# A change to a kernel

A Trainium2 kernel in raw Bass. Each change is traced through the code before it is run; then its result is given, and at the end why.

## The inputs

From the reference program:

~~~python
kernel_name = 'mk_xattn_seq_d2_seqx_r4_8b6be6'
~~~

The reference program's inputs, by name, type and shape:

~~~text
x: float32 [2, 512, 512]
ctx_1024: float32 [2, 1024, 256]
pos_1xS: int32 [1, 512]
mask_BxS_ik0: int32 [2, 512]
L0_xattn_ln_in_w: float32 [512]
L0_xattn_ln_post_attn_w: float32 [512]
L0_xattn_ln_post_cross_w: float32 [512]
L0_xattn_v_qkv: float32 [512, 1536]
L0_xattn_l_qkv: float32 [512, 1536]
L0_xattn_v_dense: float32 [512, 512]
L0_xattn_l_dense: float32 [512, 512]
L0_xattn_cq_w: float32 [512, 256]
L0_xattn_ckv_w: float32 [256, 512]
L0_xattn_cdense_w: float32 [256, 512]
L0_xattn_v_gate: float32 [512, 1376]
L0_xattn_v_up: float32 [512, 1376]
L0_xattn_v_down: float32 [1376, 512]
L0_xattn_l_gate: float32 [512, 1376]
L0_xattn_l_up: float32 [512, 1376]
L0_xattn_l_down: float32 [1376, 512]
L1_xattn_W_mem: float32 [512, 256]
L1_xattn_W_gate: float32 [512, 1024]
L1_xattn_b_gate: float32 [512]
L1_xattn_norm_w: float32 [512]
~~~

## The kernel

This version passes the check below. Parts that the changes do not touch are left out, as marked.

~~~python
import numpy as np
import concourse.bass as bass
from concourse import mybir
from contextlib import ExitStack
F32 = mybir.dt.float32
F32R = mybir.dt.float32r
BF16 = mybir.dt.bfloat16
I32 = mybir.dt.int32
U32 = mybir.dt.uint32
ALU = mybir.AluOpType
ACT = mybir.ActivationFunctionType
AX = mybir.AxisListType.X
P = 128
B, L, H = 2, 512, 512
T = B * L // P
TB = L // P
KH = H // P
NH = 16
HD = H // NH
C = 256
KC = C // P
CHD = C // NH
M = 1024
MT = M // P
# ... lines 25 to 27 left out
PAIRS = NH // 2
# ... lines 29 to 49 left out
def rotary_table():
    inv = (1.0 / np.float32(10000.0) ** (np.arange(0, HD, 2, dtype=np.float32) / np.float32(HD))).astype(np.float32)
# ... lines 52 to 89 left out
        def at(what, since, arg=0):
# ... lines 91 to 114 left out
def xattn_kernel(nc, x, ctx_in, pos, tt, ln_in_w, ln_attn_w, ln_cross_w, v_qkv, l_qkv, v_dense, l_dense,
# ... lines 116 to 124 left out
    def scratch(name, shape, dt=F32):
        return nc.dram_tensor(name, shape, dt, kind="Internal").ap()
# ... lines 127 to 129 left out
    cq_scr = scratch("cq_scr", [NH, 2, CHD, B * L])
    ck_scr = scratch("ck_scr", [NH, 2, CHD, B * M])
    cv_scr = scratch("cv_scr", [B * M, NH * 32], F32)
    ctx = ExitStack()
    with ctx:
        def sem(name):
            return ctx.enter_context(nc.semaphore(name))
        base = (nc.sbuf_base + 31) // 32 * 32
        place = [base]
        def sb_at(name, shape, dt, offset):
            return nc.alloc_sbuf_tensor_at(name, shape, dt, offset=offset)
# ... lines 141 to 154 left out
        ident = keep("ident", [P, P], F32)
# ... lines 156 to 158 left out
        rot_at = place[0]
# ... lines 160 to 170 left out
        inv_den = keep("inv_den", [P, 2, TB, 2], F32)
# ... lines 172 to 176 left out
        KB = 1024
# ... lines 178 to 187 left out
        ctx_tile = sb_at("ctx_tile", [P, B * MT, C], F32, area_b)
# ... lines 189 to 203 left out
        ckv_hi = sb_at("ckv_hi", [P, KC, 2 * C], F32R, area_f)
        ckv_lo = sb_at("ckv_lo", [P, KC, 2 * C], F32R, area_f + 4 * KB)
        ckv_raw = sb_at("ckv_raw", [P, KC, 2 * C], F32, area_c)
# ... lines 207 to 210 left out
        q_stacks, k_stacks, v_stacks = {}, {}, {}
        v_at = [area_c, area_c + 2 * KB, area_c + 4 * KB, area_c + 6 * KB, area_f, area_f + 2 * KB]
        for kind in ("self", "cross"):
            q_stacks[kind] = [sb_at(f"q_{kind}{s}", [P, 2, L], F32R, area_a + 8 * s * KB) for s in range(SLOTS)]
            k_stacks[kind] = [sb_at(f"k_{kind}{s}", [P, 2, L], F32R, area_a + (8 * s + 4) * KB) for s in range(SLOTS)]
            v_stacks[kind] = [sb_at(f"v_{kind}{s}", [P, 512], F32, v_at[s]) for s in range(SLOTS)]
# ... lines 217 to 223 stand in the diff
        cheads_out = sb_at("cheads_out", [P, TB, C], F32, area_c + 8 * KB)
        cq_raw = sb_at("cq_raw", [P, KH, C], F32, area_e)
        cq_hi = sb_at("cq_hi", [P, KH, C], F32R, area_e + 4 * KB)
        cq_lo = sb_at("cq_lo", [P, KH, C], F32R, area_e + 8 * KB)
        cd_raw = sb_at("cd_raw", [P, KC, H], F32, area_e + 12 * KB)
        cd_hi = sb_at("cd_hi", [P, KC, H], F32R, area_f + 4 * KB)
        cd_lo = sb_at("cd_lo", [P, KC, H], F32R, area_c + 12 * KB)
        pv_out = xs
# ... lines 232 to 246 left out
        wm_raw = sb_at("wm_raw", [P, KH, C], F32, area_f)
# ... lines 248 to 258 left out
        mc_hi = mem_at("mc_hi", [P, MT, C], F32R)
        mc_lo = mem_at("mc_lo", [P, MT, C], F32R)
        mc_raw = mem_at("mc_raw", [P, MT, C], F32)
        wm_hi = mem_at("wm_hi", [P, KH, C], F32R)
        wm_lo = mem_at("wm_lo", [P, KH, C], F32R)
# ... lines 264 to 272 left out
        am = mem_at("am", [P, C], F32, mem2)
# ... lines 274 to 281 left out
        banks += [pair[:, i, :] for pair in banks[PR0:PR1 + 1] for i in range(2)]
# ... lines 283 to 309 left out
        def free(ins, product):
            ins.then_inc(bank_freed[filled_as[product][0]], 1)
# ... lines 312 to 333 left out
        small_w_ready = sem("small_w_ready")
# ... lines 335 to 339 left out
        xs_done = sem("xs_done")
        by_sin_done = sem("by_sin_done")
        rotated = sem("rotated")
        stack_in = [sem(f"stack_in{i}") for i in range(SLOTS)]
        rows_in = [sem(f"rows_in{i}") for i in range(SLOTS)]
        parts_done = sem("parts_done")
# ... lines 346 to 352 stand in the diff
        hid_done = sem("hid_done")
        ring_ready = sem("ring_ready")
        others_filled = sem("others_filled")
        others_silu_done = sem("others_silu_done")
        others_hid_done = sem("others_hid_done")
        others_hi_done = sem("others_hi_done")
# ... lines 359 to 361 left out
        pool_chain = sem("pool_chain")
# ... lines 363 to 389 left out
        for kind, dmas, row_dmas in (("self", 7, 1), ("cross", 9, 2)):
            for u in range(UNITS):
                s = (u + (FIRST_FREE if kind == "cross" else 0)) % SLOTS
                slot_of[(kind, u)] = (s, slot_uses[s])
                slot_uses[s] += 1
                stack_loads[s] += 16 * dmas
                stack_full[(kind, u)] = stack_loads[s]
                row_loads[s] += 16 * row_dmas
                rows_full[(kind, u)] = row_loads[s]
# ... lines 399 to 523 left out
        for i, at in enumerate((2, 3)):
# ... lines 525 to 539 left out
        for at in range(13, 16):
# ... lines 541 to 545 left out
        def cross_prob(u, m, h):
            n = (u * CSTEPS + m) * 2 + h
            i, n = divmod(n % 16, 8)
            return cprobs[0][:, n, :] if i == 0 else cprobs[1 + n // 4][:, n % 4, :]
# ... lines 550 to 555 left out
        def keep_busy(pe, acc, n, width=L):
# ... lines 557 to 568 left out
        def _(pe):
# ... lines 570 to 582 left out
            for what, u in EARLY:
# ... lines 584 to 619 left out
                else:
                    acc = claim(pe, ("cv", u), (H0, H1, H2)[u % 3])
                    for v in range(2):
                        for k in range(KC):
                            cols = slice((2 * u + v) * P, (2 * u + v + 1) * P)
# ... lines 625 to 627 left out
            def turn_rotated(c, t):
                m = ROTATED.index((c, t))
                if m == 0:
                    acc = claim(pe, ("rotT", c, t), (W0, W1)[m % 2])
                    keep_busy(pe, acc, 8, 3 * P)
                    pe.wait_ge(rotated, m + 1)
                else:
                    pe.wait_ge(rotated, m + 1)
# ... lines 636 to 675 left out
            def attend_self():
                claim(pe, ("self", "T", 0, 0, 1), H2)
                for todo in self_steps:
                    for what, u, r in todo:
# ... lines 680 to 683 left out
                        qs, ks, vs = q_stacks["self"][slot], k_stacks["self"][slot], v_stacks["self"][slot]
# ... lines 685 to 714 left out
                        elif what == "values":
                            product = ("self", "PV", u)
# ... lines 717 to 722 left out
                            for j in range(2):
                                mm = pe.matmul(acc[j * 64:(j + 1) * 64, r * P:L],
                                               vs[:, (2 * r + j) * 64:(2 * r + j + 1) * 64],
# ... lines 726 to 730 left out
                        elif what == "turn_back":
                            wait_emptied(pe, ("self", "PV", u))
                            product = ("self", "PVT", u)
                            acc = claim(pe, product, work_bank())
                            for i in range(TB):
                                mm = pe.transpose(acc[:, i * P:(i + 1) * P], pv_out[:, u % 2, i * P:(i + 1) * P], ident[:, :])
# ... lines 737 to 739 left out
            def turn_rows(kind, u, place_):
                pe.wait_ge(parts_done, u + 1 + (0 if kind == "self" else UNITS))
                product = (kind, "max_rows", u)
                acc = claim(pe, product, place_)
                parts = max_parts[:, u % 2, :, :, :].rearrange("p a j i -> p (a j i)")
                mm = pe.transpose(acc[0:4 * TB, 0:P], parts.bitcast(F32), ident[:, :])
                fill_done(mm, product)
            def turn_heads(kind, b, src, nk, next_bank):
                pe.wait_ge(heads_done, (b + 1) * PAIRS + (0 if kind == "self" else UNITS))
                for i in range(TB):
                    product = (kind, "ctxT", b, i)
                    acc = claim(pe, product, next_bank())
                    for k in range(nk):
                        mm = pe.transpose(acc[:, k * P:(k + 1) * P], src[:, i, k * P:(k + 1) * P], ident[:, :])
# ... lines 754 to 758 left out
            def between(what, u, r):
# ... lines 760 to 765 left out
                elif what == "cq":
                    b, m = u
                    product = ("cqT", b, m)
                    if r == 0:
# ... lines 770 to 773 left out
                        pe.wait_ge(small_w_ready, 1)
                        for t in range((b + 1) * TB - 2, (b + 1) * TB):
                            wait_emptied(pe, ("actT", "cross", t))
                    mm = three(pe, banks[CQ_PLACES[b][m]][:, :], both(cq_hi, cq_lo, slice(None), r, slice(m * P, (m + 1) * P)),
                               both(actT_hi, actT_lo, slice(None), r, slice(b * L, (b + 1) * L)), r == 0, r == KH - 1)
# ... lines 779 to 783 left out
            def attend_cross():
                for todo in cross_steps:
                    for what, u, r in todo:
                        if what == "busy":
# ... lines 788 to 794 left out
                            else:
                                if ("cross", "PV", 0) not in filled_as:
                                    claim(pe, ("cross", "PV", 0), A0)
# ... lines 798 to 802 left out
                        qs, ks, vs = q_stacks["cross"][slot], k_stacks["cross"][slot], v_stacks["cross"][slot]
# ... lines 804 to 825 left out
                            turn_rows("cross", u, turn_bank())
                        elif what == "values":
                            product = ("cross", "PV", u)
                            if r == 0 and product not in filled_as:
                                claim(pe, product, A0)
                            acc = banks[A0]
# ... lines 832 to 843 stand in the diff
                                fill_done(mm, product)
                        elif what == "turn_back":
                            product = ("cross", "PVT", u)
                            acc = claim(pe, product, turn_bank())
# ... lines 848 to 856 stand in the diff
            attend_self()
            wait_weights(pe, "dense")
# ... lines 859 to 865 stand in the diff
                if n < T:
                    wait_emptied(pe, ("cross", "ctxT", n // TB, n % TB))
                    acc = claim(pe, ("cdense", n), (A0, A1)[n % 2])
                    for k in range(KC):
                        mm = three(pe, acc[:, :], both(actT_hi, actT_lo, slice(None), k, slice(n * P, (n + 1) * P)),
                                   both(cd_hi, cd_lo, slice(None), k, slice(None)), k == 0, k == KC - 1)
# ... lines 872 to 874 left out
            def block_product(q):
# ... lines 876 to 884 left out
                for g in range(2):
                    dst = acc[0:w, g, 0:n] if e == 0 else acc[0:w, g, 0:n].rearrange("p (b n) -> p b n", b=B)
                    for k in range(KH):
                        c0 = (2 * k + g) * FS[f] + i * P
                        mm = three(pe, dst, both(ff_hi[s], ff_lo[s], slice(None), slice(c0, c0 + w)),
                                   (tokens(actT_hi, e, k, b), tokens(actT_lo, e, k, b)), k == 0, k == KH - 1)
                fill_done(mm, product)
            def down(cut, t):
# ... lines 893 to 900 left out
                for i, q in enumerate(qs):
                    w, (hi, lo), cols = block_rows(q), ring_at(q), slice(at * P, (at + 1) * P)
                    mm = three(pe, acc[:, :], (hi[:, cols], lo[:, cols]),
# ... lines 904 to 906 left out
            def others(f):
# ... lines 908 to 913 left out
                for pair in OTHERS:
                    for i in range(nb):
# ... lines 916 to 918 left out
                        for g in range(2):
                            dst = banks[W0][0:w, g * 2 * P:(g + 1) * 2 * P].rearrange("p (b n) -> p b n", b=B)
                            for k in range(KH):
                                c0 = (2 * k + g) * FS[f] + i * P
                                mm = three(pe, dst, both(ff_hi[s], ff_lo[s], slice(None), slice(c0, c0 + w)),
                                           (pair_tokens(actT_hi, k, *pair), pair_tokens(actT_lo, k, *pair)), k == 0, k == KH - 1)
# ... lines 925 to 927 left out
                    for at in range(2):
                        if d:
                            pe.wait_ge(others_added, d)
                        cols = slice(at * P, (at + 1) * P)
                        for i in range(nb):
                            w = min(P, FS[f] - i * P)
                            mm = three(pe, banks[W1][:, :], (other_hi[0:w, i, cols], other_lo[0:w, i, cols]),
# ... lines 935 to 939 left out
            def turn_weight(g):
# ... lines 941 to 945 left out
                for d in range(KH):
                    mm = pe.transpose(acc[:, d * P:(d + 1) * P], src[:, d, k * P:(k + 1) * P], ident[:, :])
# ... lines 948 to 958 left out
            def turn_context_pair(b, g):
# ... lines 960 to 963 left out
                for k in range(KC):
                    for u in range(2):
                        mm = pe.transpose(acc[:, (2 * k + u) * P:(2 * k + u + 1) * P],
                                          mc_raw[:, 2 * g + u, k * P:(k + 1) * P], ident[:, :])
                fill_done(mm, product)
            for what, u, i in PREP:
# ... lines 970 to 973 left out
                elif what == "hsT":
                    wait_emptied(pe, ("down", 1 if u in LAST else 0, len(FS) - 1, u))
                    acc = claim(pe, ("hsT", u), (W0, W1)[u % 2])
                    for k in range(KH):
                        mm = pe.transpose(acc[:, k * P:(k + 1) * P], hs[:, u, k * P:(k + 1) * P], ident[:, :])
# ... lines 979 to 1002 left out
            for n in range(T + 2):
# ... lines 1004 to 1051 left out
                if 1 <= n <= T:
# ... lines 1053 to 1059 left out
                    for m in range(MT):
                        if m % 4 == 0:
                            wait_emptied(pe, ("attnT", t, m // 4))
                        mm = three(pe, acc[:, 0:C], both(attnT_hi, attnT_lo, slice(None), m, slice(None)),
                                   both(mc_hi, mc_lo, slice(None), m, slice(None)), m == 0, m == MT - 1)
# ... lines 1065 to 1069 left out
        def _(act):
            def hi_part(product, dst, src_of):
                acc = wait_filled(act, product)
                hi_no[product] = len(hi_no) + 1
                act.activation(dst, src_of(acc), ACT.Copy).then_inc(hi_done, 1)
# ... lines 1075 to 1093 left out
            def copy_high(cut, i=None):
                s = cut_at[cut][0]
                for hi, lo, raw in weight_pieces(cut)[slice(None) if i is None else slice(i, i + 1)]:
                    act.activation(hi, raw, ACT.Copy).then_inc(high_copied[s], 1)
# ... lines 1098 to 1107 left out
            act.activation(ckv_hi[:, :, :], ckv_raw[:, :, :], ACT.Copy).then_inc(ckv_hi_done, 1)
            squares("in", 0, None)
            squares("in", 1, None)
            for what, u in EARLY:
                if what == "ctxT":
                    cols = slice(2 * u * P, 2 * (u + 1) * P)
                    hi_part(("ctxT", u), ctxT_hi[:, :, cols], lambda a: a[:, :].rearrange("p (k t) -> p k t", k=KC))
# ... lines 1115 to 1133 left out
            def evict(c, t):
                acc = wait_filled(act, ("qkv", c, t, 0))
                if c == "v":
# ... lines 1137 to 1140 left out
                    dst, src = v_tile[:, t % 2, :, 0:HD], acc[:, :].rearrange("p (h d) -> p h d", h=NH)
                else:
                    m = ROTATED.index((c, t))
                    if m >= 2:
                        act.wait_ge(by_sin_done, m - 1)
                        act.wait_ge(rotated, m - 1)
                    dst, src = mixed[:, m % 2, :], acc[:, :]
                free(act.activation(dst, src, ACT.Copy, scale=is_l[:, t:t + 1]), ("qkv", c, t, 0))
# ... lines 1149 to 1166 left out
            def rows_of_maxima(kind, u):
                acc = wait_filled(act, (kind, "max_rows", u))
                v = u + (0 if kind == "self" else UNITS)
                if v == 0:
                    act.wait_ge(rotated, 2 * T)
                if v >= 1:
                    act.wait_ge(rows_in[slot_of[key(v - 1)][0]], rows_full[key(v - 1)])
                free(act.activation(rows_out[0:4 * TB, :], acc[0:4 * TB, 0:P], ACT.Copy), (kind, "max_rows", u))
                if kind == "cross":
                    return
                wait_emptied(act, (kind, "max_rows", u))
                slot = slot_of[(kind, u)][0]
                act.dma_start(raw32(q_stacks[kind][slot][ONES:ONES + 2, :, :]),
                              raw32(rows_out[0:4 * TB, :])).then_inc(rows_in[slot], 16)
            def take_values(kind, u):
# ... lines 1182 to 1188 stand in the diff
                    for what, u, r in todo:
                        if what == "rot":
                            staged_hi(("rotT", *ROTATED[u - 2]))
                        elif what == "max_rows":
                            rows_of_maxima("self", u)
                        elif what == "probs":
                            n = u * TB + r
                            if n >= 4:
                                lu, lr = divmod(n - 4, TB)
                                if lr == 3:
                                    wait_filled(act, ("self", "PV", lu))
                                else:
                                    act.wait_ge(values_done, 3 * lu + lr + 1)
                            for j in range(2):
                                acc = wait_filled(act, ("self", "T", u, r, j))
                                free(act.activation(probs[:, n % 4, j, r * P:L], acc[:, r * P:L], ACT.Exp, scale=scale),
# ... lines 1205 to 1217 left out
            def load_first_ff(part):
# ... lines 1219 to 1221 left out
                if which < 2:
                    ks_ = slice(half * KH // 2, (half + 1) * KH // 2)
                    dst = ff_raw[0][:, 0:a].rearrange("p (k g n) -> p k g n", k=KH, g=2)[:, ks_, which, :]
                    src = (gate_w, up_w)[which][0].rearrange("(k p) n -> p k n", p=P)[:, ks_, 0:fw]
                else:
                    rows_ = (slice(0, 2 * P), slice(2 * P, fw))[half]
                    cols = slice(a + (0, 2 * H)[half], a + (2 * H, fw // P * H)[half])
                    dst = ff_raw[0][:, cols].rearrange("p (k n) -> p k n", n=H)
                    src = down_w[0][rows_, :].rearrange("(k p) n -> p k n", p=P)
                act.dma_start(dst, src).then_inc(raw_in[0], 16)
            def attend_cross():
                scale = 1.0 / np.sqrt(CHD)
                for todo in cross_steps:
                    for what, u, r in todo:
# ... lines 1236 to 1238 left out
                        elif what == "probs":
                            m, h = r
                            c = m // 2
                            if h == 0:
                                if u >= 1 and c < TB - 1:
                                    act.wait_ge(quads_done, (TB - 1) * (u - 1) + c + 1)
                                elif u >= 1:
                                    wait_filled(act, ("cross", "PV", u - 1))
                            acc = wait_filled(act, ("cross", "T", u, m, h))
                            free(act.activation(cross_prob(u, m, h), acc[:, :], ACT.Exp, scale=scale),
                                 ("cross", "T", u, m, h))
                            if (m, h) == (1, 1) and 2 <= u < 8:
                                if u == 2:
                                    act.wait_ge(small_w_ready, 2)
# ... lines 1253 to 1269 left out
            def next_piece(nxt, i):
                c = ff_cuts.index(nxt)
                if i == 0:
                    act.wait_ge(raw_in[cut_at[nxt][0]], raw_count[nxt])
                    if c == 1:
                        wait_filled(act, ("cross", "PV", UNITS - 1))
# ... lines 1276 to 1282 left out
            def others(f):
# ... lines 1284 to 1286 left out
                for pair in OTHERS:
                    for i in range(nb):
# ... lines 1289 to 1295 left out
                        act.activation(other_hi[0:w, i, :], other_hid[0:w, :], ACT.Copy).then_inc(others_hi_done, 1)
                    d += 2
                act.wait_ge(others_down, d)
            def weight_hi(g):
                dst = wmT_hi[:, g, :] if g < KC else wgT_hi[:, g - KC, :]
                hi_part(("wT", g), dst, lambda a: a[:, :])
            for what, q in FF_ORDER:
# ... lines 1303 to 1319 left out
                act.activation(ring_at(q)[0], hid_t[0:w, q % 2, 0:n], ACT.Copy).then_inc(hi_done, 1)
# ... lines 1321 to 1323 left out
            act.activation(wm_hi[:, :, :], wm_raw[:, :, :], ACT.Copy).then_inc(wm_hi_done, 1)
            def turned_context(b, g):
                cols = slice((b * MT + 2 * g) * P, (b * MT + 2 * g + 2) * P)
# ... lines 1327 to 1339 left out
            def context_hi(b):
# ... lines 1341 to 1343 left out
                act.activation(mc_hi[:, :, :], mc_raw[:, :, :], ACT.Copy).then_inc(mc_hi_done, 1)
# ... lines 1345 to 1373 left out
        def _(dve):
            chain = [0]
            def link(ins):
                chain[0] += 1
                ins.then_inc(dve_chain, 1)
                dve.wait_ge(dve_chain, chain[0])
# ... lines 1380 to 1388 left out
            def act_lo(product, t, n=KH):
                cols = slice(t * P, (t + 1) * P)
                lo_part(product, actT_lo[:, 0:n, cols], actT_hi[:, 0:n, cols], lambda a: tiles(a, n))
            def normed(stage, t):
# ... lines 1393 to 1396 left out
                dve.scalar_tensor_tensor(out=xs[:, t % 2, :], in0=hs[:, t, :],
                                         scalar=rstd[:, NORMS.index(stage), t:t + 1], in1=w_row[:, :],
                                         op0=ALU.mult, op1=ALU.mult).then_inc(xs_done, 1)
# ... lines 1400 to 1403 left out
            dve.tensor_tensor(mask_rows[:, 0, :], mask_rows[:, 0, :], mask_rows[:, 1, :], ALU.mult).then_inc(mask_rows_done, 1)
# ... lines 1405 to 1408 left out
            for what, u in EARLY:
                if what == "ctxT":
                    cols = slice(2 * u * P, 2 * (u + 1) * P)
                    lo_part(("ctxT", u), ctxT_lo[:, :, cols], ctxT_hi[:, :, cols],
                            lambda a: a[:, :].rearrange("p (k t) -> p k t", k=KC))
                elif what == "masks":
                    acc = wait_filled(dve, ("masks",))
                    link(dve.tensor_copy(is_v[:, :], acc[:, 0:T]))
                    dve.tensor_scalar(is_l[:, :], is_v[:, :], -1.0, 1.0, ALU.mult, ALU.add).then_inc(masks_ready, 1)
                    dve.wait_ge(masks_ready, 1)
                    ins = dve.tensor_copy(pos_i[:, :], acc[:, T:T + TB])
# ... lines 1420 to 1451 left out
            def add_expert(product, t, e):
                acc = wait_filled(dve, product)
                def add():
                    free(dve.scalar_tensor_tensor(out=hs[:, t, :], in0=acc[:, :], scalar=masks[e][:, t:t + 1],
                                                  in1=hs[:, t, :], op0=ALU.mult, op1=ALU.add), product)
                if e == 0:
                    add()
                else:
                    with dve.If(vision[t] > 0):
                        add()
# ... lines 1462 to 1468 left out
            for c, t in SEQ:
# ... lines 1470 to 1474 left out
                dst = v_tile[:, t % 2, :, 0:HD] if c == "v" else mixed[:, m % 2, :]
                src = acc[:, :].rearrange("p (h d) -> p h d", h=NH) if c == "v" else acc[:, :]
                with dve.If(vision[t] > 0):
                    ins = dve.scalar_tensor_tensor(out=dst, in0=src, scalar=masks[1][:, t:t + 1], in1=dst,
                                                   op0=ALU.mult, op1=ALU.add)
                    free(ins, ("qkv", c, t, 1))
# ... lines 1481 to 1492 left out
                link(dve.tensor_tensor(by_cos[:, m % 2, :].rearrange("p (a d) -> p a d", d=HD // 2), heads,
                                       rot[:, t % TB, 0:HD // 2].unsqueeze(1).to_broadcast([P, 2 * NH, HD // 2]), ALU.mult))
                dve.wait_ge(by_sin_done, m + 1)
                dve.tensor_tensor(by_cos[:, m % 2, :], by_cos[:, m % 2, :], by_sin[:, m % 2, :], ALU.add).then_inc(rotated, 1)
# ... lines 1497 to 1500 left out
            def parts_of_maxima(kind, u):
                v = u + (0 if kind == "self" else UNITS)
# ... lines 1503 to 1505 left out
                link(dve.tensor_copy(max_parts[:, u % 2, 0, :, :], row_max[:, u % 2, :, :]))
                dve.tensor_tensor(max_parts[:, u % 2, 1, :, :], row_max[:, u % 2, :, :],
                                  max_parts[:, u % 2, 0, :, :].bitcast(F32), ALU.subtract).then_inc(parts_done, 1)
            def attend_self():
                for todo in self_steps:
                    for what, u, r in todo:
                        if what == "rot":
                            staged_lo(("rotT", *ROTATED[u - 2]))
                        elif what == "scores":
                            for n in (2 * r, 2 * r + 1):
# ... lines 1516 to 1521 left out
                                free(dve.tensor_tensor_reduce(out=acc[:, 0:width], in0=acc[:, 0:width],
                                                              in1=hide[:, L - width:L], scale=-1.0, scalar=-NEG,
                                                              op0=ALU.add, op1=ALU.min,
# ... lines 1525 to 1529 left out
                        elif what == "turn_back":
                            acc = wait_filled(dve, ("self", "PVT", u))
                            pair = u % PAIRS
# ... lines 1533 to 1535 left out
                            v4 = acc[:, :].rearrange("p (i j d) -> p i j d", i=TB, j=2)
                            link(dve.reciprocal(inv_den[:, u % 2, :, :], v4[:, :, :, HD]))
                            dst = heads_out[:, :, 2 * pair * HD:(2 * pair + 2) * HD].rearrange("p i (j d) -> p i j d", j=2)
                            ins = dve.tensor_tensor(dst, v4[:, :, :, 0:HD],
                                                    inv_den[:, u % 2, :, :].unsqueeze(3).to_broadcast([P, TB, 2, HD]), ALU.mult)
                            ins.then_inc(heads_done, 1)
                            dve.wait_ge(heads_done, u + 1)
# ... lines 1543 to 1558 left out
            def attend_cross():
                for todo in cross_steps:
                    for what, u, r in todo:
                        between(what, u, r)
                        if what == "scores":
# ... lines 1564 to 1568 left out
                            free(dve.tensor_reduce(row_max[:, u % 2, j, i:i + 1], acc[:, :, :].rearrange("p a b -> p (a b)"),
                                                   AX, ALU.max, negate=True), product)
                        elif what == "max_parts":
                            for i in (TB - 2, TB - 1):
                                wait_emptied(dve, ("cross", "S", u, 1, i))
                            parts_of_maxima("cross", u)
                        elif what == "turn_back":
                            acc = wait_filled(dve, ("cross", "PVT", u))
                            pair = u % PAIRS
# ... lines 1578 to 1589 stand in the diff
                            for i in range(TB):
                                act_lo(("cross", "ctxT", u, i), u * TB + i, KC)
            dve.wait_ge(consts_ready, 5)
            attend_self()
            dve.wait_ge(w_row_in, 32)
            for todo in MIDDLE:
                for item in todo:
# ... lines 1597 to 1599 left out
            for n in range(T + 3):
                if n < T:
                    acc = wait_filled(dve, ("cdense", n))
                    free(dve.tensor_tensor(hs[:, n, :], acc[:, :], hs[:, n, :], ALU.add), ("cdense", n))
# ... lines 1604 to 1610 left out
            def others(f):
# ... lines 1612 to 1614 left out
                for pair in OTHERS:
                    for i in range(nb):
# ... lines 1617 to 1620 left out
                        dve.tensor_tensor(other_hid[0:w, :], banks[W0][0:w, 2 * P:4 * P], other_silu[0:w, :], ALU.mult)\
# ... lines 1622 to 1626 left out
                    for t in pair:
                        d += 1
                        dve.wait_ge(others_down, d)
                        dve.scalar_tensor_tensor(out=hs[:, t, :], in0=banks[W1][:, :], scalar=is_v[:, t:t + 1],
                                                 in1=hs[:, t, :], op0=ALU.mult, op1=ALU.add).then_inc(others_added, 1)
# ... lines 1632 to 1640 left out
            for what, q in FF_ORDER:
                if what == "down":
# ... lines 1643 to 1645 left out
                    free(dve.scalar_tensor_tensor(out=hs[:, t, :], in0=acc[:, :], scalar=masks[e][:, t:t + 1],
                                                  in1=hs[:, t, :], op0=ALU.mult, op1=ALU.add), product)
# ... lines 1648 to 1665 left out
                free(dve.tensor_tensor(hid_t[0:w, q % 2, 0:n], acc[0:w, 1, 0:n], silu_t[0:w, q % 2, 0:n], ALU.mult), ("block", q))
# ... lines 1667 to 1674 left out
            def turned_context(b, g):
                cols = slice((b * MT + 2 * g) * P, (b * MT + 2 * g + 2) * P)
                lo_part(("mcT", b, g), mcT_lo[:, :, cols], mcT_hi[:, :, cols],
                        lambda a: a[:, :].rearrange("p (k t) -> p k t", k=KC))
            for what, u, i in PREP:
# ... lines 1680 to 1687 left out
                elif i == KH - 1:
                    b, m = u
                    cols = slice(b * L, (b + 1) * L)
                    lo_part(("qm", b, m), qm_lo[:, m, cols], qm_hi[:, m, cols], lambda a: a[:, 0, :])
# ... lines 1692 to 1696 left out
            for n in range(T + 3):
                if 2 <= n < T + 2:
                    lo_part(("amT", n - 2), amT_lo[:, :, :], amT_hi[:, :, :], lambda a: tiles(a, KC))
                if n < T:
                    acc = wait_filled(dve, ("ms", n))
                    link(dve.tensor_reduce(row_max[:, n % 2, 0, 0:1], acc[:, :, :].rearrange("p a b -> p (a b)"), AX,
                                           ALU.max, negate=True))
                    dve.tensor_scalar(den[:, 0, n:n + 1], row_max[:, n % 2, 0, 0:1], float(1.0 / np.sqrt(H)), None, ALU.mult)\
# ... lines 1705 to 1709 left out
                if n >= 3:
                    t = n - 3
                    dve.wait_ge(rstd_done, 3 * T + t + 1)
                    dve.scalar_tensor_tensor(out=xs[:, t % 2, :], in0=xs[:, t % 2, :], scalar=rstd[:, 3, t:t + 1],
                                             in1=w_row[:, :], op0=ALU.mult, op1=ALU.mult).then_inc(row_done, 1)
                if 2 <= n < T + 2:
# ... lines 1716 to 1719 left out
                    ins = dve.tensor_tensor(stage0[:, :], acc[:, :], bias_row[:, :], ALU.add)
# ... lines 1721 to 1725 left out
                    ins = dve.scalar_tensor_tensor(out=stage0[:, :], in0=stage1[:, :], scalar=1.0,
                                                   in1=acc[:, :], op0=ALU.add, op1=ALU.mult)
                    free(ins, ("mctx", t))
# ... lines 1729 to 1731 left out
                    dve.scalar_tensor_tensor(out=xs[:, t % 2, :], in0=stage0[:, :], scalar=0.5,
                                             in1=hs[:, t, :], op0=ALU.mult, op1=ALU.add).then_inc(fused_done, 1)
# ... lines 1734 to 1736 left out
                if 1 <= n <= T:
                    t = n - 1
                    acc = wait_filled(dve, ("am", t))
                    link(dve.reciprocal(inv_den[:, t % 2, 0, 0:1], den[:, 1, t:t + 1]))
                    if t >= 1:
                        wait_filled(dve, ("amT", t - 1))
                    ins = dve.tensor_scalar(am[:, :], acc[:, 0:C], inv_den[:, t % 2, 0, 0:1], None, ALU.mult)
                    free(ins, ("am", t))
# ... lines 1745 to 1752 left out
        def _(pool):
            chain = [0]
            def link(ins):
                chain[0] += 1
                ins.then_inc(pool_chain, 1)
                pool.wait_ge(pool_chain, chain[0])
            pool.memset(tt_next[:, :], 0).then_inc(next_zeroed, 1)
            link(pool.memset(ident[:, :], 0.0))
            pool.affine_select(out=ident[:, :], in_=ident[:, :], compare_op=ALU.not_equal, fill=1.0, base=0,
# ... lines 1762 to 1764 left out
            pool.memset(cv_tile[:, :, :, CHD:2 * CHD], 1.0).then_inc(consts_ready, 1)
            def split(hi, lo, raw, ready):
                link(pool.tensor_copy(hi, raw))
# ... lines 1768 to 1775 left out
            def norm_scale(stage, t):
                i = NORMS.index(stage)
                pool.wait_ge(squares_done, i * T + t + 1)
                link(pool.tensor_scalar(sum_sq[:, i, t:t + 1], sum_sq[:, i, t:t + 1], 1.0 / H, EPS, ALU.mult, ALU.add))
# ... lines 1780 to 1782 left out
            link(pool.memset(ident_bf[:, :], 0.0))
            link(pool.affine_select(out=ident_bf[:, :], in_=ident_bf[:, :], compare_op=ALU.not_equal, fill=1.0, base=0,
                                    pattern=[[-1, P]], channel_multiplier=1))
            link(pool.memset(hide_t[:, :], 0.0))
            link(pool.affine_select(out=hide_t[:, :], in_=hide_t[:, :], compare_op=ALU.is_ge, fill=NEG, base=0,
# ... lines 1788 to 1803 left out
            for c, t in SEQ:
# ... lines 1805 to 1814 left out
                if m >= 2:
                    pool.wait_ge(rotated, m - 1)
# ... lines 1817 to 1819 left out
                sin = rot[:, t % TB, hd:2 * hd].unsqueeze(1).to_broadcast([P, NH, hd])
                nsin = rot[:, t % TB, 2 * hd:3 * hd].unsqueeze(1).to_broadcast([P, NH, hd])
                pool.tensor_tensor(b4[:, :, 0, :], m4[:, :, 1, :], nsin, ALU.mult)
                pool.tensor_tensor(b4[:, :, 1, :], m4[:, :, 0, :], sin, ALU.mult).then_inc(by_sin_done, 1)
# ... lines 1824 to 1830 left out
                elif t == TB and c == "k":
                    pool.wait_ge(squares_done, T)
                    pool.wait_ge(consts_ready, 4)
                    link(pool.memset(hide[:, :], 0.0))
                    pool.affine_select(out=hide[:, L - P:L], in_=hide[:, L - P:L], compare_op=ALU.is_ge, fill=NEG, base=0,
                                       pattern=[[-1, P]], channel_multiplier=1).then_inc(consts_ready, 1)
            pool.wait_ge(by_sin_done, 2 * T)
            wait_used(pool, ("qkv", "v", T - 1, 0), ("qkv", "v", T - 1, 1))
            wait_used(pool, ("qkv", "q", T - 1, 0), ("qkv", "q", T - 1, 1))
            set_ones(range(2, SLOTS))
            wait_used(pool, ("qkv", "k", T - 1, 0), ("qkv", "k", T - 1, 1))
            pool.wait_ge(raw_in[0], 16 * 2 * KH)
            for hi, lo, raw in weight_pieces("dense"):
                split(hi, lo, raw, weights_ready[0])
# ... lines 1845 to 1854 stand in the diff
                for g in GROUPS:
                    pool.memset(raw32(k_stacks["cross"][slot][g + 32:g + 64, :, :]), 1.0).then_inc(stack_set, 1)
                    pool.wait_ge(stack_set, SLOTS + 2 * u + g // 64 + 1)
            for t in range(T):
                norm_scale("cross", t)
            pool.wait_ge(small_w_in, 32)
            wait_filled(pool, ("self", "ctxT", B - 1, TB - 1))
            split(cd_hi[:, :, :], cd_lo[:, :, :], cd_raw[:, :, :], small_w_ready)
# ... lines 1863 to 1871 left out
            for t in range(T):
                pool.wait_ge(squares_done, 3 * T + t + 1)
                link(pool.tensor_scalar(sum_sq[:, 3, t:t + 1], sum_sq[:, 3, t:t + 1], 1.0 / H, EPS, ALU.mult, ALU.add))
                pool.tensor_tensor(rstd[:, 3, t:t + 1], sum_sq[:, 3, t:t + 1], minus_half[:, :], ALU.pow).then_inc(rstd_done, 1)
        @block.sync
        def _(sp):
            def rows(w):
                return w.rearrange("(k p) n -> p k n", p=P)
            def row_on_all(v):
                return v.rearrange("(a n) -> a n", a=1).to_broadcast([P, H])
# ... lines 1882 to 1908 left out
            def store_staged(product, dst, view):
                z = stage_no[product]
                wait_emptied(sp, product)
                sp.dma_start(dst[0], view(raw32(stage_hi[:, z % 2, :]))).then_inc(stage_out[z % 2], 16)
                sp.dma_start(dst[1], view(raw32(stage_lo[:, z % 2, :]))).then_inc(stage_out[z % 2], 16)
# ... lines 1914 to 1917 left out
            def load_self(u):
                b, pair, slot = u // PAIRS, u % PAIRS, slot_of[("self", u)][0]
                qs, ks, vs = q_stacks["self"][slot], k_stacks["self"][slot], v_stacks["self"][slot]
                if u >= SLOTS:
                    wait_filled(sp, ("self", "PV", u - SLOTS))
                feats = slice(2 * pair * HD, (2 * pair + 2) * HD)
# ... lines 1924 to 1928 left out
                sp.dma_start(vs[:, :].rearrange("p (k c) -> p k c", k=TB),
                             v_scr[b * L:(b + 1) * L, pair * 128:(pair + 1) * 128].rearrange("(k p) c -> p k c", p=P))\
                  .then_inc(stack_in[slot], 16)
            def load_cross_keys(u):
                b, pair, slot = u // PAIRS, u % PAIRS, slot_of[("cross", u)][0]
                ks, vs = k_stacks["cross"][slot], v_stacks["cross"][slot]
                if u < SLOTS:
                    wait_filled(sp, ("self", "PV", UNITS - SLOTS + u))
                    sp.wait_ge(stack_set, SLOTS + 2 * u + 2)
                else:
                    wait_filled(sp, ("cross", "PV", u - SLOTS))
                heads = ck_scr[2 * pair:2 * pair + 2, :, :, b * M:(b + 1) * M].rearrange("j a d n -> (a d) j n")
                for h, g in enumerate(GROUPS):
                    keys = heads[:, :, h * L:(h + 1) * L]
                    sp.dma_start(raw32(ks[g:g + 2 * CHD, :, :]), keys).then_inc(stack_in[slot], 16)
                    sp.dma_start(raw32(ks[g + 2 * CHD:g + CROWS, :, :]), keys[0:CHD, :, :]).then_inc(stack_in[slot], 16)
                sp.dma_start(vs[:, :].rearrange("p (k c) -> p k c", k=MT),
                             cv_scr[b * M:(b + 1) * M, pair * 64:(pair + 1) * 64].rearrange("(k p) c -> p k c", p=P))\
                  .then_inc(stack_in[slot], 16)
            def load_cross_queries(u):
                b, pair, slot = u // PAIRS, u % PAIRS, slot_of[("cross", u)][0]
                qs = q_stacks["cross"][slot]
                heads = cq_scr[2 * pair:2 * pair + 2, :, :, b * L:(b + 1) * L].rearrange("j a d n -> (a d) j n")
                for g in GROUPS:
                    sp.dma_start(raw32(qs[g:g + CHD, :, :]), heads[0:CHD, :, :]).then_inc(stack_in[slot], 16)
                    sp.dma_start(raw32(qs[g + CHD:g + CROWS, :, :]), heads).then_inc(stack_in[slot], 16)
# ... lines 1955 to 2011 left out
            sp.wait_ge(small_w_ready, 1)
# ... lines 2013 to 2037 left out
            wait_filled(sp, ("cross", "PV", UNITS - 1))
# ... lines 2039 to 2083 left out
~~~

## The check

Each version is built for the chip and then run in the instruction-level simulator with its race detector on. The run must end, and the outputs must be finite and agree with the reference within bounds. A version can fail by a data race, a semaphore race, a deadlock, NaN or inf, wrong values, a read of memory that it has not written, or a refusal by the build. The simulator fills memory that was never written with NaN and refuses most reads of bytes that still belong to an earlier tile.

## Change 1, to the kernel above

~~~diff
--- before.py
+++ after.py
@@ -217,7 +217,6 @@
         rows_out = sb_at("rows_out", [P, P], F32R, rot_at + 256)
         hide = square_out
         probs = sb_at("probs", [P, 4, 2, L], F32, area_b)
-        add_halves = sb_at("add_halves", [P, 2, 2 * CHD], F32, rot_at)
         cprobs = [sb_at(f"cprobs{i}", [P, n, L], F32, at)
                   for i, (n, at) in enumerate(((8, area_b), (4, actT_hi_at + 8 * KB), (4, actT_lo_at + 8 * KB)))]
         heads_out = sb_at("heads_out", [P, TB, H], F32, area_c + 8 * KB)
@@ -346,7 +345,6 @@
         max_row_ready = sem("max_row_ready")
         values_done = sem("values_done")
         quads_done = sem("quads_done")
-        halves_ready = sem("halves_ready")
         heads_done = sem("heads_done")
         stack_set = sem("stack_set")
         silu_done = sem("silu_done")
@@ -832,12 +830,14 @@
                             for j in range(2):
                                 for h in range(2):
                                     wait_emptied(pe, ("cross", "T", u, 2 * r + j, h))
-                            for j in range(2):
-                                for h in range(2):
-                                    block_no = 2 * (r + TB * h) + j
-                                    mm = pe.matmul(acc[(2 * j + h) * 32:(2 * j + h + 1) * 32, :],
-                                                   vs[:, block_no * 32:(block_no + 1) * 32],
-                                                   cross_prob(u, 2 * r + j, h), start=(r == 0), stop=(r == TB - 1))
+                            for h in range(2):
+                                for a in range(2):
+                                    for j in range(2):
+                                        block_no = 2 * (r + TB * h) + j
+                                        mm = pe.matmul(acc[(2 * a + j) * 32:(2 * a + j + 1) * 32, 0:L // 2],
+                                                       vs[:, block_no * 32:(block_no + 1) * 32],
+                                                       cross_prob(u, 2 * r + j, h)[:, a * L // 2:(a + 1) * L // 2],
+                                                       start=(r == 0 and h == 0), stop=(r == TB - 1 and h == 1))
                             if r < TB - 1:
                                 mm.then_inc(quads_done, 1)
                             else:
@@ -848,9 +848,8 @@
                             if u == UNITS - 1:
                                 keep_busy(pe, acc[:, :], 4)
                             wait_emptied(pe, ("cross", "PV", u))
-                            for i in range(TB):
-                                mm = pe.matmul(acc[:, i * 64:(i + 1) * 64], pv_out[:, u % 2, i * P:(i + 1) * P],
-                                               add_halves[:, :, :].rearrange("p j d -> p (j d)"), start=True, stop=True)
+                            for i in range(2):
+                                mm = pe.transpose(acc[:, i * P:(i + 1) * P], pv_out[:, u % 2, i * P:(i + 1) * P], ident[:, :])
                             fill_done(mm, product)
                         elif what == "context":
                             turn_heads("cross", u, cheads_out, KC, turn_bank)
@@ -859,7 +858,6 @@
             for todo in MIDDLE:
                 for item in todo:
                     between(*item)
-            pe.wait_ge(halves_ready, 1)
             attend_cross()
             pe.wait_ge(small_w_ready, 2)
             for n in range(T + 3):
@@ -1182,7 +1180,8 @@
                 acc = wait_filled(act, (kind, "PV", u))
                 if u >= 2:
                     wait_filled(act, (kind, "PVT", u - 2))
-                free(act.activation(pv_out[:, u % 2, :], acc[:, :], ACT.Copy), (kind, "PV", u))
+                cols = slice(0, L if kind == "self" else L // 2)
+                free(act.activation(pv_out[:, u % 2, cols], acc[:, cols], ACT.Copy), (kind, "PV", u))
             def attend_self():
                 scale = 1.0 / np.sqrt(HD)
                 for todo in self_steps:
@@ -1578,12 +1577,14 @@
                             if u == PAIRS:
                                 for i in range(TB):
                                     wait_filled(dve, ("cross", "ctxT", 0, i))
-                            v4 = acc[:, 0:2 * C].rearrange("p (a i j d) -> p a i j d", a=2, i=TB, j=2)[:, 0, :, :, :]
-                            link(dve.reciprocal(inv_den[:, u % 2, :, :], v4[:, :, :, CHD]))
-                            dst = cheads_out[:, :, 2 * pair * CHD:(2 * pair + 2) * CHD].rearrange("p i (j d) -> p i j d", j=2)
-                            dve.tensor_tensor(dst, v4[:, :, :, 0:CHD],
-                                              inv_den[:, u % 2, :, :].unsqueeze(3).to_broadcast([P, TB, 2, CHD]), ALU.mult)\
-                               .then_inc(heads_done, 1)
+                            v4 = acc[:, 0:2 * P].rearrange("p (i s d) -> p i s d", i=2, s=4)
+                            inv = inv_den[:, u % 2, :, :].rearrange("p i j -> p (i j)").rearrange("p (i s) -> p i s", i=2)
+                            link(dve.reciprocal(inv, v4[:, :, :, CHD]))
+                            for a in range(2):
+                                dst = cheads_out[:, 2 * a:2 * a + 2, 2 * pair * CHD:(2 * pair + 2) * CHD]
+                                ins = dve.tensor_tensor(dst.rearrange("p i (j d) -> p i j d", j=2), v4[:, :, 2 * a:2 * a + 2, 0:CHD],
+                                                        inv[:, :, 2 * a:2 * a + 2].unsqueeze(3).to_broadcast([P, 2, 2, CHD]), ALU.mult)
+                            ins.then_inc(heads_done, 1)
                             dve.wait_ge(heads_done, UNITS + u + 1)
                             dve.sem_inc(bank_freed[filled_as[("cross", "PVT", u)][0]], 1)
                         elif what == "context":
@@ -1845,10 +1846,6 @@
             pool.wait_ge(small_w_in, 16)
             split(cq_hi[:, :, :], cq_lo[:, :, :], cq_raw[:, :, :], small_w_ready)
             pool.wait_ge(small_w_ready, 1)
-            pool.wait_ge(rotated, 2 * T)
-            halves = ident[:, :].rearrange("p (j h d) -> p j h d", j=2, h=2)
-            pool.tensor_tensor(add_halves[:, :, :], halves[:, :, 0, :], halves[:, :, 1, :], ALU.add).then_inc(halves_ready, 1)
-            pool.wait_ge(halves_ready, 1)
             for u in range(SLOTS):
                 slot = slot_of[("cross", u)][0]
                 wait_filled(pool, ("self", "PV", UNITS - SLOTS + u))
~~~

### Trace

1. Hunks in order.
   - `add_halves` (256 bytes per partition at `rot_at`) is dropped.
   - Semaphore `halves_ready` is dropped.
   - The PE cross "values" loop writes bank A0 at partitions `(2a+j)*32`, columns 0:256, with h inside the accumulation.
   - PE cross "turn_back" makes two fp32 transposes through `ident` in place of four matmuls.
   - The PE wait on `halves_ready` before `attend_cross()` goes.
   - ScalarE `take_values` copies 256 columns for cross.
   - VectorE cross "turn_back" gets a new `v4`, an `inv` view and two multiplies.
   - Pool loses a wait on `rotated`, the add, and a wait on `halves_ready`.

2. Meaning of the indices. `vs` is loaded as `p (k c)` with k = 8 key blocks and 64 columns per block, so 32 columns per head: 16 values and 16 ones (`cv_tile[:, :, :, CHD:2 * CHD]` is set to 1.0). `block_no = 2 * (r + TB * h) + j` is key block r+4h, head j. For r=0, h=1, j=1 it is 9, columns 288:320: block 4, head 1. For r=3, h=1, j=1 it is 15, columns 480:512, the end of `vs`. The moving operand `cross_prob(u, 2 * r + j, h)` is unchanged in its indices: head j, key block r+4h. Values and probabilities pair correctly.

3. Does the slice split the queries correctly? `a * L // 2` gives 0 and 256, and `(a + 1) * L // 2` gives 256 and 512. The output is [32, 256] from a stationary [128, 32] and a moving [128, 256]. Shapes agree. Output starts are partitions 0, 32, 64 and 96, legal quadrant starts. The columns take 1 KiB of one 2 KiB bank.

4. Could one group's start clear another's bits? At r=0, h=0 four matmuls start, at partitions 0 (a0 j0), 32 (a0 j1), 64 (a1 j0) and 96 (a1 j1). The Trainium skill's PSUM page says `first_mm` clears the bank only over the quadrants written. Each group owns one quadrant, so none clears another. At r=0, h=1 start is False and the bits for columns 0:256 are set, so it adds. At r=1 and r=2 all eight add. At r=3, h=1 stop is True. Each group sums 4 × 2 = 8 key blocks, which is all 1024 keys. The half-sum formerly done with `add_halves` is now in the accumulation, for the denominator rows too.

5. Are all the probabilities ready at the first matmul? The loop over j and h with `wait_emptied(pe, ("cross", "T", u, 2 * r + j, h))` precedes the whole block, so changing the order inside is harmless. The last `mm` is h=1, a=1, j=1, and matmuls complete in program order, so `quads_done` or the fill covers all eight. ScalarE overwrites chunk c for u≥1 after `quads_done` reaches 3(u-1)+c+1. For u=1, c=0 that is 1, raised by r=0 of unit 0. One increment per r<3 still gives 3 per unit, and the last chunk waits for PV.

6. Evacuation. `cols = slice(0, L if kind == "self" else L // 2)`: self copies 0:512 as before, cross copies 0:256, exactly the written columns, on all 128 partitions. The `free` still gives one increment. Reuse of `pv_out[:, u % 2]` is held by `wait_filled(act, (kind, "PVT", u - 2))`, and the fill is raised by the last transpose, which reads after the first. Columns 256:512 of `pv_out` hold old data in cross. Does anything read them? The transposes read `i * P:(i + 1) * P` for i=0,1, thus 0:256 only. Closed.

7. Transposes. Input [128,128] F32 with `ident` F32 into acc columns 0:128 and 128:256. The operand types are those of the self transpose into an fp32 bank. `ident` is a kept tensor that PE also reads in `turn_rows` and `turn_heads`, and its writer on Pool is at the start. Its readiness for PE must precede the first self transpose; the exact wait is in left-out lines, but self units run earlier on the same queue. For u=UNITS-1, `keep_busy(pe, acc[:, :], 4)` fills the bank first. An fp32 transpose is a complete one-instruction result for its columns, with the call's default flags, as in the self turn. The order is preserved on PE.

8. Layout after the transpose. Input column i*128+q on partition 32(2a+j)+d is query a*256+i*128+q. The output is therefore acc[q, i*128 + 32s + d] with s=2a+j, for query block 2a+i. `v4` is `acc[:, 0:2 * P]` split into i=2, s=4, d=32; 2·4·32=256. Index CHD=16 is the first ones row, the denominator. All of `v4` has been written.

9. The `inv` view. `inv_den` is [P,2,TB=4,2]; `[:, u % 2]` gives [P,4,2], contiguous, joined to 8 and split to [P,2,4]. The reciprocal input `v4[:, :, :, CHD]` is [P,2,4]. For a=0, `dst` is blocks 0:2, in0 is `v4[:, :, 0:2, 0:16]`, inv is `[:, :, 0:2]`, broadcast to [P,2,2,16]. For a=1: blocks 2:4 and s 2:4. Block 2a+i matches step 8. The sample a=1, i=0, j=1 gives s=3, query block 2, head column 2·pair+1. Correct.

10. Legality of the multiply. It has one PSUM input, one SBUF input and an SBUF output. Free dimensions are (i, j, d): output strides 256, 16, 1; in0 128, 32, 1; in1 4, 1, 0. That is three free dimensions, within the three 3-D patterns that the Trainium skill's page on DVE operands gives this instruction. The reciprocal has two free dimensions.

11. Is the reciprocal visible to the multiplies? `link` increments `dve_chain` and waits, so yes for both. Only the a=1 multiply increments `heads_done`. Could PE read a=0's blocks early? Both are on VectorE, whose queue is strict FIFO. The Trainium skill's VectorE page warns that a DRAIN alone is not a visibility fence for a following read; here the reader waits on the later write's completion. The a=0 results are the same in size and issued before it, so its tail lands before the later op's completion. The two writes are disjoint blocks.

12. Counts. `heads_done` gains one per unit, so `dve.wait_ge(heads_done, UNITS + u + 1)` is met, and `sem_inc` of `bank_freed` follows it. The bank is not released before both reads are done. `turn_heads` waits for (b+1)*PAIRS+UNITS, also unchanged.

13. Removed Pool wait: did `pool.wait_ge(rotated, 2 * T)` protect the next memsets of `k_stacks["cross"]`? They follow `wait_filled(pool, ("self", "PV", UNITS - SLOTS + u))`. That unit belongs to the last batch, whose keys and queries come from the rotated tiles, so the wait implies the rotation as far as those stacks need it. `rows_out`, in the same `rot_at` area, is guarded on ScalarE by `act.wait_ge(rotated, 2 * T)`. The Pool writer at `rot_at` itself is gone.

14. Removed PE wait: it also implied `small_w_ready` of 1. The cq products carry `pe.wait_ge(small_w_ready, 1)`, and the cross stacks have their own load semaphores plus `stack_set` on the sync queue. No printed reader of `add_halves` or waiter of `halves_ready` remains.

15. Weighing. No fault was found. The riskiest new access is the four accumulation groups sharing bank A0 with four starts; the output slice `(2 * a + j) * 32` closes it by giving each a quadrant. Second is the lone increment after two multiplies, closed by VectorE's FIFO. The forecast is a pass, with a small remainder for left-out lines.

Verdict before the run: it passes the check (chance of passing: 93 in 100).

### Result

The version passed the check. It also gave the right result on a Trainium2 chip.

## Why change 1 passed

A near version failed with a data race:

~~~text
RaceCondition: Serialization hazard (Pool instruction with Q7 core 2 writing SBUF partitions 32-47 then Pool instruction with Q7 core 0 writing SBUF partitions 32-47): the earlier instruction is Pool instruction #109 and engine Pool is only synchronized with Pool instructions through #108 when the current instruction issues; two Q7 cores both reading, or both writing, the same 16 SBUF partitions at the same time can corrupt data and hang the Pool engine (seen on trn2 hardware). Make the Pool engine wait for the earlier instruction's completion before it issues the current one.
Earlier instruction:
[cut]
~~~

From that version to this one:

~~~diff
--- before.py
+++ after.py
@@ -1846,4 +1846,5 @@
             pool.wait_ge(small_w_in, 16)
             split(cq_hi[:, :, :], cq_lo[:, :, :], cq_raw[:, :, :], small_w_ready)
+            pool.wait_ge(small_w_ready, 1)
             for u in range(SLOTS):
                 slot = slot_of[("cross", u)][0]
~~~

The easiest place to break was Pool, where the change removes the add and `pool.wait_ge(halves_ready, 1)`. The `cq` split is now followed directly by the ones memsets of the cross key stacks.

The split works on all 128 partitions, so its core 2 writes 32-47. The memset of `k_stacks["cross"][slot][g + 32:g + 64, :, :]` with g = 0 starts at partition 32. Cores are counted from the operand's start, so core 0 writes 32-47 there. `wait_filled(pool, ("self", "PV", UNITS - SLOTS + u))` waits for the TensorEngine and says nothing about Pool's own previous write.

The kept `pool.wait_ge(small_w_ready, 1)` does, since the split is handed that semaphore as its ready signal. Without that one line the near version stops with core 2 writing 32-47 and then core 0 writing 32-47, synchronized only through #108 when #109 was needed. The pair is cut from the message; it is likely the last split instruction and the first such memset.

The rule comes from the message. The Trainium skill adds that consecutive Pool instructions are no barrier between cores. Before the change the later `halves_ready` wait also stood between them.

The new matmul groups hold too: each owns one quadrant of A0, so no start clears another's bits.

The trace in hindsight. The forecast was right. Steps 4, 8 and 9 decided it: one quadrant per group, the layout after the transposes, and the matching `inv` view all recount correctly. The trace is incomplete at step 13: it tested the removed `rotated` wait, but not whether the split and the next memset, now neighbours on Pool, put different cores on the same partitions. The kept `small_w_ready` wait that closes this is never named for it; step 14 uses that semaphore only for TensorEngine reads. Step 7 left the first wait for `ident` to unprinted lines, and the result settles that doubt, as it does the read in step 11 that relied on `link` and the single increment.

To carry over. When a Pool instruction and its wait are removed, check the two Pool instructions that become neighbours: if their start partitions differ and they share 16-partition groups, a wait on the earlier one's completion must remain.
